# A change to a kernel

A Trainium2 kernel in Tile for eight cores. Each change is traced through the code before it is run; then its result is given, and at the end why.

## The inputs

From the reference program:

~~~python
kernel_name = 'mk_macaron_d1_jaxref_r8_7b8864'
_drawn_inputs = setup_float32
def setup_float32(seed: int=0):
    np.random.seed(seed)
    _w = jnp.asarray
    def _L0_attn_setup():
        import jax, jax.numpy as jnp
        import numpy as np
        B, S, E, H, G = (2, 256, 256, 16, 4)
        D = E // H
        key = jax.random.key(0)
        ks = jax.random.split(key, 7)
        scale = 1.0 / np.sqrt(E)
        x = jax.random.normal(ks[0], (B, S, E), dtype=jnp.float32)
        Wq = jax.random.normal(ks[1], (H, E, D), dtype=jnp.float32) * scale
        bq = jax.random.normal(ks[2], (H, D), dtype=jnp.float32) * 0.02
        Wk = jax.random.normal(ks[3], (G, E, D), dtype=jnp.float32) * scale
        bk = jax.random.normal(ks[4], (G, D), dtype=jnp.float32) * 0.02
        Wv = jax.random.normal(ks[5], (G, E, D), dtype=jnp.float32) * scale
        bv = jax.random.normal(ks[6], (G, D), dtype=jnp.float32) * 0.02
        return {'x': x, 'Wq': Wq, 'bq': bq, 'Wk': Wk, 'bk': bk, 'Wv': Wv, 'bv': bv}
    _L0_attn_in = _L0_attn_setup()
    def _L0_ffn_setup():
        import jax, jax.numpy as jnp
        import numpy as np
        H, I, E = (256, 512, 8)
        B, S = (2, 256)
        key = jax.random.key(0)
        ks = jax.random.split(key, 5)
        scale = 0.02
        return {'hidden_states': jax.random.normal(ks[0], (B, S, H), dtype=jnp.float32), 'router_w': jax.random.normal(ks[1], (H, E), dtype=jnp.float32) * scale, 'gate_w': jax.random.normal(ks[2], (E, H, I), dtype=jnp.float32) * scale, 'up_w': jax.random.normal(ks[3], (E, H, I), dtype=jnp.float32) * scale, 'down_w': jax.random.normal(ks[4], (E, I, H), dtype=jnp.float32) * scale}
    _L0_ffn_in = _L0_ffn_setup()
    _d = {'L0_attn_x': _L0_attn_in['x'], 'L0_attn_Wq': _L0_attn_in['Wq'], 'L0_attn_bq': _L0_attn_in['bq'], 'L0_attn_Wk': _L0_attn_in['Wk'], 'L0_attn_bk': _L0_attn_in['bk'], 'L0_attn_Wv': _L0_attn_in['Wv'], 'L0_attn_bv': _L0_attn_in['bv'], 'L0_ffn_router_w': _L0_ffn_in['router_w'], 'L0_ffn_gate_w': _L0_ffn_in['gate_w'], 'L0_ffn_up_w': _L0_ffn_in['up_w'], 'L0_ffn_down_w': _L0_ffn_in['down_w']}
    _x0 = _d['L0_attn_x']
    _d['L0_attn_x'] = jax.random.normal(jax.random.fold_in(jax.random.key(0), 1), (8, 256, 256), dtype=_x0.dtype)
    del _x0
    return _d
def setup_float32(seed=0):
    import zlib
    import numpy as np
    out = dict(_drawn_inputs(seed))
    spreads = {}
    factors = {'L0_attn_bq': 8.0,
     'L0_attn_bk': 8.0,
     'L0_ffn_router_w': 4.376,
     'L0_ffn_gate_w': 4.08,
     'L0_ffn_up_w': 4.045,
     'L0_ffn_down_w': 4.043}
    for name, (base, spread) in spreads.items():
        noise = np.random.default_rng([zlib.crc32(name.encode()), seed]).standard_normal(out[name].shape)
        drawn = base * np.exp(spread * noise) if base else spread * noise
        out[name] = jnp.asarray(drawn.astype(out[name].dtype))
    for name, factor in factors.items():
        out[name] = (out[name] * factor).astype(out[name].dtype)
    return out
def setup_inputs():
    return {k: jnp.asarray(v).astype(jnp.bfloat16) for k, v in setup_float32(0).items()}
~~~

## The kernel

This version passes the check below. Parts that the changes do not touch are left out, as marked.

~~~python
import concourse.bass as bass
from concourse import mybir
from concourse.libnrt import ArmIdentity, get_dma_mask_from_physical
from concourse.replica_groups import get_hbm_peer
F32 = mybir.dt.float32
F16 = mybir.dt.float16
BF = mybir.dt.bfloat16
U32 = mybir.dt.uint32
I32 = mybir.dt.int32
A = mybir.AluOpType
ACT = mybir.ActivationFunctionType
AX = mybir.AxisListType
E = mybir.EngineType
P = 128
CAP = 64
SCAP = 32
DEPTH = 4
NE = 8
def input_shard_spec():
    half = ("hbm", None, None)
    return {
        "L0_attn_x": (("core_a", "core_b", "hbm"), None, None),
        "L0_ffn_gate_w": half,
        "L0_ffn_up_w": half,
        "L0_ffn_down_w": half,
    }
def kernel(tc, ins, outs):
# ... lines 28 to 32 left out
    ) as pp:
        def pa(dt=F32, n=512, name="pa"):
            return pp.tile([P, n], dt, name=name, tag="pa", bufs=4)
        def pl(k, name="pl"):
            return pp.tile([P, 512], F32, name=name, tag=f"pl{k}", bufs=1)
        x0 = wp.tile([P, 2, 256], BF, name="x0")
        nc.sync.dma_start(out=x0[:], in_=x_d[0].rearrange("(t p) h -> p t h", p=P))
        rwb = wp.tile([P, 2, NE], BF, name="rwb")
        nc.scalar.dma_start(out=rwb[:], in_=ins["L0_ffn_router_w"].rearrange("(p j) e -> p j e", j=2))
        gate = [wp.tile([P, 4, 2, 512], BF, name=f"gate{k}") for k in range(2)]
        up = [wp.tile([P, 4, 2, 512], BF, name=f"up{k}") for k in range(2)]
        down = [wp.tile([P, 4, 4, 256], BF, name=f"down{k}") for k in range(2)]
        sync_dep = mybir.DependencyInfo(mybir.DependencyClass.Sync, mybir.DependencyReason.DATA)
        loads = []
        def load(out, in_):
            d = nc.sync.dma_start(out=out, in_=in_)
            if len(loads) >= DEPTH:
                tc.add_manual_dep(d.ins, loads[-DEPTH].ins.name, sync_dep, reason="pace")
            loads.append(d)
# ... lines 52 to 55 left out
        wqc = wp.tile([P, 16, 2, 16], BF, name="wqc")
        wkc = wp.tile([P, 4, 2, 16], BF, name="wkc")
        wv = wp.tile([P, 4, 2, 16], BF, name="wv")
# ... lines 59 to 61 left out
        bq4 = wp.tile([P, 4, 32], BF, name="bq4")
        bvr = wp.tile([P, 64], BF, name="bvr")
        onesf = wp.tile([P, P], F32, name="onesf")
        nc.vector.memset(onesf[:], 1.0)
        zer = wp.tile([P, 512], F16, name="zer")
        nc.vector.memset(zer[:], 0.0)
        mones = wp.tile([P, P], BF, name="mones")
        nc.vector.memset(mones[:], -1.0 / 256.0)
        ones16 = wp.tile([P, 256], F16, name="ones16")
        nc.vector.memset(ones16[:], 1.0)
        big16 = wp.tile([P, P], F16, name="big16")
        nc.gpsimd.memset(big16[:], 64.0)
        mhalf = wp.tile([P, 1], F32, name="mhalf")
        nc.gpsimd.memset(mhalf[:], -0.5)
        two16 = wp.tile([P, P], F16, name="two16")
        nc.gpsimd.memset(two16[:], 2.0)
        mean16 = wp.tile([P, P], F16, name="mean16")
        nc.gpsimd.memset(mean16[:], 1.0 / 128.0)
        epst = wp.tile([P, 1], F32, name="epst")
        nc.vector.memset(epst[:], 1e-5)
        def diag(dt, name):
            t = wp.tile([P, P], dt, name=name)
            nc.gpsimd.affine_select(
                out=t[:], in_=onesf[:], pattern=[[-1, P]], compare_op=A.is_equal, fill=0.0, base=0, channel_multiplier=1
            )
            return t
        idb = diag(BF, "idb")
        tri = wp.tile([P, P], F16, name="tri")
# ... lines 90 to 92 left out
        iota8 = wp.tile([P, NE], F32, name="iota8")
# ... lines 94 to 96 left out
        off8 = wp.tile([P, NE], F16, name="off8")
# ... lines 98 to 100 left out
        iota_l = wp.tile([P, 12, CAP], F16, name="iota_l")
        for lo, n in ((0, 8), (8, 4)):
# ... lines 103 to 111 left out
        iota = wp.tile([P, NE, CAP], F16, name="iota")
# ... lines 113 to 115 left out
        keep = wp.tile([P, 4, P], F16, name="keep")
# ... lines 117 to 121 left out
        tsel = wp.tile([P, 4, P], F16, name="tsel")
# ... lines 123 to 130 left out
        wq = wp.tile([P, 2, 4, 4, 32], BF, name="wq")
        wk = wp.tile([P, 2, 4, 32], BF, name="wk")
        nc.gpsimd.memset(wq[:], 0.0)
        nc.gpsimd.memset(wk[:], 0.0)
        kbd = wp.tile([P, 4, 256], F16, name="kbd")
        nc.gpsimd.memset(kbd[:], 0.0)
        vau = wp.tile([P, 2, 4, 17], F16, name="vau")
        nc.gpsimd.memset(vau[:], 1.0)
        def pad_attention_weights():
            for j in range(2):
                nc.gpsimd.tensor_copy(
                    out=wq[:, j, :, :, 0:16], in_=wqc[:].rearrange("p (g t) j d -> p j t g d", t=4)[:, j]
                )
                nc.gpsimd.tensor_copy(out=wk[:, j, :, 0:16], in_=wkc[:, :, j])
        rwf = wp.tile([P, 2, NE], F32, name="rwf")
        rwh = wp.tile([P, 2, NE], BF, name="rwh")
        rwl = wp.tile([P, 2, NE], BF, name="rwl")
        def prepare_router():
            ncs_ps = pa(name="ncs_ps")
            for j in range(2):
                nc.tensor.matmul(ncs_ps[:, 0:NE], lhsT=mones[:], rhs=rwb[:, j], start=j == 0, stop=j == 1)
            nc.vector.tensor_tensor(
                out=rwf[:], in0=rwb[:], in1=ncs_ps[:, 0:NE].unsqueeze(1).to_broadcast([P, 2, NE]), op=A.add
            )
            nc.vector.tensor_copy(out=rwh[:], in_=rwf[:])
            nc.vector.tensor_tensor(out=rwl[:], in0=rwf[:], in1=rwh[:], op=A.subtract)
        class Norm:
            def __init__(self, tag=""):
                self.st = sp.tile([P, 2, 6], F32, name=tag + "st")
                self.mv = sp.tile([P, 2, 2], F32, name=tag + "mv")
                self.lnv = sp.tile([P, 2], F32, name=tag + "lnv")
                self.rstd = sp.tile([P, 2], F32, name=tag + "rstd")
                self.xn = sp.tile([P, 2, 256], F16, name=tag + "xn")
            def bn(self, x, t):
                nc.vector.bn_stats(out=self.st[:, t], in_=x[:, t])
            def aggr(self, t):
                nc.vector.bn_aggr(out=self.mv[:, t], in_=self.st[:, t])
            def stats(self, x, t):
                self.bn(x, t)
                self.aggr(t)
            def scale(self, lo, hi):
                nc.scalar.activation(out=self.lnv[:, lo:hi], in_=self.mv[:, lo:hi, 1], func=ACT.Ln, bias=epst[:])
                nc.scalar.activation(out=self.rstd[:, lo:hi], in_=self.lnv[:, lo:hi], func=ACT.Exp, scale=-0.5)
            def scale_pool(self, t):
                vpe = sp.tile([P, 1], F32, name="vpe")
                nc.gpsimd.tensor_scalar(
                    out=vpe[:], in0=self.mv[:, t, 1:2], scalar1=1e-5, scalar2=None, op0=A.add
                )
                nc.gpsimd.tensor_tensor(out=self.rstd[:, t : t + 1], in0=vpe[:], in1=mhalf[:], op=A.pow)
            def on_pool(self, x, t):
                nc.gpsimd.tensor_scalar(
                    out=self.xn[:, t], in0=x[:, t], scalar1=self.mv[:, t, 0:1], scalar2=self.rstd[:, t : t + 1],
                    op0=A.subtract, op1=A.mult,
                )
            def on_dve(self, x, t):
                nc.vector.tensor_scalar(
                    out=self.xn[:, t], in0=x[:, t], scalar1=self.mv[:, t, 0:1], scalar2=self.rstd[:, t : t + 1],
                    op0=A.subtract, op1=A.mult,
                )
        def warm(wm, n, cols=512):
            for _ in range(n):
                nc.tensor.matmul(wm[:, 0:cols], lhsT=zer[:, 0:P], rhs=zer[:, 0:cols], start=True, stop=True)
        class Route:
            def __init__(self, x, xdt, ident, rws, nrm, split=False, tag=""):
                self.x, self.xdt, self.ident, self.rws, self.nrm, self.split = x, xdt, ident, rws, nrm, split
                self.cap = SCAP if split else CAP
                self.xT = sp.tile([P, 2, 2, P], xdt, name=tag + "xT")
                self.m8 = sp.tile([P, 2, 8], F32, name=tag + "m8")
                self.ix = sp.tile([P, 2, 8], U32, name=tag + "ix")
                self.oh = sp.tile([P, 2, NE], F16, name=tag + "oh")
                self.cj = sp.tile([P, 2, NE], F32, name=tag + "cj")
                self.code = sp.tile([P, 2], F32, name=tag + "code")
                self.disp = sp.tile([P, 2 + split, NE, self.cap], F16, name=tag + f"disp{self.cap}")
                self.dT = sp.tile([P, 2 + split, NE * self.cap // P, P], F16, name=tag + f"dT{self.cap}")
                self.over = sp.tile([P, NE], F16, name=tag + "over")
                self.lg, self.cd = {}, {}
            def room(self, lo, hi, ps=None):
                n = hi - lo
                ps = ps or pa(name="rt_ps")
                self.lg[lo] = ps[:, 0 : n * NE].rearrange("p (t e) -> p t e", t=n)
                self.cd[lo] = ps[:, 256 : 256 + n * NE].rearrange("p (t e) -> p t e", t=n)
            def transpose(self, t, ps, on_act):
                v = ps[:].bitcast(self.xdt)[:, 0:256].rearrange("p (j n) -> p j n", j=2)
                for j in range(2):
                    nc.tensor.transpose(v[:, j], self.x[:, t, bass.ds(j, P, step=2)], self.ident[:])
                if on_act:
                    nc.scalar.copy(out=self.xT[:, t], in_=v)
                else:
                    nc.vector.tensor_copy(out=self.xT[:, t], in_=v)
            def logits(self, lo, hi):
                terms = [(j, rw) for j in range(2) for rw in self.rws]
                for t in range(lo, hi):
                    for i, (j, rw) in enumerate(terms):
                        nc.tensor.matmul(
                            self.lg[lo][:, t - lo], lhsT=self.xT[:, t, j], rhs=rw[:, j], start=i == 0,
                            stop=i == len(terms) - 1,
                        )
            def pick(self, lo, hi):
                for t in range(lo, hi):
                    nc.vector.max(out=self.m8[:, t], in_=self.lg[lo][:, t - lo])
                for t in range(lo, hi):
                    nc.vector.max_index(out=self.ix[:, t], in_max=self.m8[:, t], in_values=self.lg[lo][:, t - lo])
                nc.vector.tensor_tensor(
                    out=self.oh[:, lo:hi], in0=iota8[:].unsqueeze(1).to_broadcast([P, hi - lo, NE]),
                    in1=self.ix[:, lo:hi, 0:1].to_broadcast([P, hi - lo, NE]), op=A.is_equal,
                )
            def rank(self, lo, hi):
                for t in range(lo, hi):
                    cd = self.cd[lo][:, t - lo]
                    nc.tensor.matmul(cd, lhsT=ones16[:, 0:P], rhs=off8[:], start=True, stop=False)
                    if t and self.split:
                        nc.tensor.matmul(cd, lhsT=mean16[:], rhs=self.over[:], start=False, stop=False)
                    elif t:
                        nc.tensor.matmul(cd, lhsT=ones16[:, 0:P], rhs=self.oh[:, 0], start=False, stop=False)
                    nc.tensor.matmul(cd, lhsT=tri[:], rhs=self.oh[:, t], start=False, stop=True)
            def codes(self, lo, hi):
                nc.vector.tensor_tensor(out=self.cj[:, lo:hi], in0=self.cd[lo], in1=self.oh[:, lo:hi], op=A.mult)
                nc.vector.tensor_reduce(out=self.code[:, lo:hi], in_=self.cj[:, lo:hi], axis=AX.X, op=A.add)
            def spill(self, ps):
                nc.tensor.matmul(ps[:, 0:NE], lhsT=ones16[:, 0:P], rhs=self.oh[:, 0], start=True, stop=True)
                nc.vector.tensor_scalar(
                    out=self.over[:], in0=ps[:, 0:NE], scalar1=float(-SCAP), scalar2=0.0, op0=A.add, op1=A.max
                )
            def spilled(self, eng):
                eng.tensor_scalar(
                    out=self.code[:, 0:1], in0=self.code[:, 0:1], scalar1=float(-SCAP), scalar2=None, op0=A.add
                )
                self.dispatch(2, 0, NE, 0, eng)
            def dispatch(self, k, lo, hi, t=None, eng=None):
                t = k if t is None else t
                (eng or nc.vector).tensor_scalar(
                    out=self.disp[:, k, lo:hi], in0=iota[:, lo:hi, 0 : self.cap], scalar1=self.code[:, t : t + 1],
                    scalar2=None, op0=A.is_equal,
                )
            def slots(self, hf, dst, act):
                ex = slice(hf * 4, hf * 4 + 4)
                ps = [pl(2 * hf + j, name=f"xs_ps{j}") for j in range(2)]
# ... lines 268 to 278 left out
            def slots_of(self, k, t, ps, start, stop):
                for j in range(2):
                    nc.tensor.matmul(
                        ps[j], lhsT=self.nrm.xn[:, t, bass.ds(j, P, step=2)], rhs=self.disp[:, k], start=start, stop=stop
                    )
            def back(self, t, on_act, ps=None):
                ps = ps or pa(F16, 1024, name="dT_ps")
                n = NE * self.cap // P
                d = self.disp[:, t].rearrange("p e c -> p (e c)")
                v = ps[:, 0 : n * P].rearrange("p (k n) -> p k n", k=n)
                for k in range(n):
                    nc.tensor.transpose(v[:, k], d[:, k * P : (k + 1) * P], id16[:])
                if on_act:
                    nc.scalar.copy(out=self.dT[:, t], in_=v)
                else:
                    nc.vector.tensor_copy(out=self.dT[:, t], in_=v)
            def prob(self):
                mlg = sp.tile([P, 2], F32, name="mlg")
                nc.vector.tensor_tensor(out=mlg[:], in0=self.m8[:, :, 0], in1=self.nrm.rstd[:], op=A.mult)
                th = sp.tile([P, 2], F32, name="th")
                nc.scalar.activation(out=th[:], in_=mlg[:], func=ACT.Tanh, scale=0.5)
                self.sc = sp.tile([P, 2], F32, name="sc")
                nc.vector.tensor_scalar(out=self.sc[:], in0=th[:], scalar1=1.0, scalar2=0.25, op0=A.add, op1=A.mult)
        def gate_up(i, src, col):
# ... lines 303 to 311 left out
            sg = sp.tile([P, 4, CAP], F32, name="sg", bufs=3)
            nc.scalar.activation(out=sg[:], in_=gu[:, 0], func=ACT.Silu)
            h = sp.tile([P, 4, CAP], F16, name="h", bufs=8)
            nc.vector.tensor_tensor(out=h[:], in0=sg[:], in1=gu[:, 1], op=A.mult)
            return h
        def ffn_down(k, dst, on_act, pairs):
            y_ps = pl(k, name=f"y_ps{k}")
            for c in range(4):
                for r, i, h in pairs:
                    nc.tensor.matmul(
                        y_ps[CAP * r : CAP * (r + 1), 0:256], lhsT=h[:, c], rhs=down[i // 4][:, i % 4, c], start=c == 0,
                        stop=c == 3,
                    )
            if on_act:
                nc.scalar.copy(out=dst[:], in_=y_ps[:, 0:256])
            else:
                nc.vector.tensor_copy(out=dst[:], in_=y_ps[:, 0:256])
        def gate_up2(i, src, ps=None):
            ps = ps or pa(name="gu_ps")
            gu = ps[:].rearrange("p (k e m c) -> p k e m c", k=2, e=2, m=4)
            for e in range(2):
                for k, w in ((0, gate), (1, up)):
                    for m in range(4):
                        for j in range(2):
                            nc.tensor.matmul(
                                gu[:, k, e, m], lhsT=w[(i + e) // 4][:, (i + e) % 4, j, m * P : (m + 1) * P],
                                rhs=src[:, j, (i + e) * SCAP : (i + e + 1) * SCAP], start=j == 0, stop=j == 1,
                            )
            sg = sp.tile([P, 2, 4, SCAP], F32, name="sg2", bufs=3)
            nc.scalar.activation(
                out=sg[:].rearrange("p e m c -> p (e m c)"), in_=ps[:, 0:256], func=ACT.Silu
            )
            h = sp.tile([P, 2, 4, SCAP], F16, name="h2", bufs=8)
            nc.vector.tensor_tensor(
                out=h[:].rearrange("p e m c -> p (e m c)"), in0=sg[:].rearrange("p e m c -> p (e m c)"),
                in1=ps[:, 256:512], op=A.mult,
            )
            return h
        def down2(b, hs, ps, dst, on_act):
            for c in range(4):
                for r in range(4):
                    nc.tensor.matmul(
                        ps[SCAP * r : SCAP * (r + 1), 0:256], lhsT=hs[r // 2][:, r % 2, c], rhs=down[b][:, r, c],
                        start=c == 0, stop=c == 3,
                    )
            if on_act:
                nc.scalar.copy(out=dst[:], in_=ps[:, 0:256])
            else:
                nc.vector.tensor_copy(out=dst[:], in_=ps[:, 0:256])
        def unpermute2(rt, parts, ps):
            terms = [(d, k, ys[k]) for d, ys in parts for k in range(2)]
            for n, (d, k, y) in enumerate(terms):
                nc.tensor.matmul(
                    ps[:, 0:256], lhsT=rt.dT[:, d, k], rhs=y[:], start=n == 0, stop=n == len(terms) - 1
                )
        def evacuate(dst, ps, act=(0, 1)):
            for j in range(2):
                if j in act:
                    nc.scalar.copy(out=dst[:, j], in_=ps[j])
                else:
                    nc.vector.tensor_copy(out=dst[:, j], in_=ps[j])
        def unpermute(rt, slots, first, o_ps=None):
            o_ps = o_ps or [pa(name="o_ps") for t in range(2)]
            for k, y in enumerate(slots, first):
                for t in range(2):
                    nc.tensor.matmul(o_ps[t][:, 0:256], lhsT=rt.dT[:, t, k], rhs=y[:], start=k == 0, stop=k == 3)
            return o_ps
        def combine(rt, o_ps, xo, t):
            nc.vector.scalar_tensor_tensor(
                out=xo[:, t], in0=o_ps[t][:, 0:256], scalar=rt.sc[:, t : t + 1], in1=rt.x[:, t], op0=A.mult, op1=A.add
            )
        def first_ffn(x, xo):
# ... lines 384 to 404 left out
            xs = [sp.tile([P, 2, 256], F16, name=f"xs{hf}") for hf in range(2)]
# ... lines 406 to 413 left out
            ys = [sp.tile([P, 256], F16, name=f"ys{k}") for k in range(4)]
# ... lines 415 to 440 left out
        class Wide:
            def __init__(self):
                self.rz = [wp.tile([P, 16], F32, name=f"rz{t}") for t in range(2)]
                self.bad = wp.tile([P, 2, 16], F16, name="bad")
                self.most = wp.tile([1, 3], I32, name="most")
            def sums(self, t):
                c = sp.tile([P, 16], F32, name="rzc")
                nc.gpsimd.tensor_scalar(
                    out=c[:], in0=self.rz[t][:], scalar1=1.0 / 60000.0, scalar2=512.0, op0=A.max, op1=A.min
                )
                d = sp.tile([P, 16], F32, name="rzd")
                nc.gpsimd.tensor_tensor(out=d[:], in0=c[:], in1=self.rz[t][:], op=A.subtract)
                nc.gpsimd.tensor_scalar(out=self.bad[:, t], in0=d[:], scalar1=0.0, scalar2=0.0, op0=A.is_equal, op1=A.is_equal)
            def count(self, ps, rt1, rt2):
                for t in range(2):
                    nc.tensor.matmul(ps[:, 0:NE], lhsT=ones16[:, 0:P], rhs=rt1.oh[:, t], start=t == 0, stop=t == 1)
# ... lines 457 to 469 left out
            def load(self, k):
                return nc.values_load(self.most[0:1, k : k + 1], min_val=0, max_val=16384)
        def more_slots(rt, xo, rounds):
            with tc.For_i(0, rounds, 1):
                nc.vector.tensor_scalar(out=rt.code[:], in0=rt.code[:], scalar1=float(-SCAP), scalar2=None, op0=A.add)
                xs = sp.tile([P, 2, 256], F16, name="mxs")
                ps = [pl(j, name="mxs_ps")[:, 0:256] for j in range(2)]
                for d in (2, 1):
                    rt.dispatch(d, 0, NE, d % 2)
                    rt.slots_of(d, d % 2, ps, d == 2, d == 1)
                    rt.back(d, True, pl(1 + d, name="mdT_ps")[:].bitcast(F16))
                evacuate(xs, ps)
                ys = []
                for b in range(2):
                    hs = [gate_up2(4 * b + 2 * k, xs, pl(k, name="mgu")) for k in range(2)]
                    y = sp.tile([P, 256], F16, name="mys")
                    down2(b, hs, pl(2 + b, name="my_ps"), y, True)
                    ys.append(y)
                for d in (2, 1):
# ... lines 489 to 494 left out
        def wide_path(xs, xo):
            x = wp.tile([P, 2, 256], F32, name="wx")
            xnT = wp.tile([P, 2, 256], F16, name="wxnT")
            negm = wp.tile([P, P], F32, name="negm")
# ... lines 499 to 503 left out
            def norm():
                nrm = Norm("w")
                for t in range(2):
                    nrm.stats(x, t)
                nrm.scale(0, 2)
                for t in range(2):
                    nrm.on_dve(x, t)
                for t in range(2):
                    tp = pa(F16, 1024, name="tp")
                    tv = tp[:, 0:256].rearrange("p (j n) -> p j n", j=2)
                    for j in range(2):
                        nc.tensor.transpose(tv[:, j], nrm.xn[:, t, bass.ds(j, P, step=2)], id16[:])
                    nc.vector.tensor_copy(out=xnT[:, :, t * P : (t + 1) * P], in_=tv)
                return nrm
            def ffn(acc):
                rt = Route(x, F32, idf, (rwf,), norm(), tag="w")
                rt.room(0, 2)
                for t in range(2):
                    rt.transpose(t, pl(t, name="xT_ps"), True)
                rt.logits(0, 2)
                rt.pick(0, 2)
                rt.prob()
                oh = sp.tile([P, 2, 12], F32, name="ohw")
                for t in range(2):
                    for lo, n in ((0, 8), (8, 4)):
                        nc.vector.tensor_scalar(
                            out=oh[:, t, lo : lo + n], in0=rt.oh[:, t, 0:n], scalar1=rt.sc[:, t : t + 1], scalar2=None,
                            op0=A.mult,
                        )
                w = sp.tile([P, 2, NE], F32, name="ww")
                for t in range(2):
                    nc.gpsimd.tensor_copy(out=w[:, t], in_=oh[:, t, bass.ds(nc.gpsimd.snap((pid_pool % 2) * 4), NE)])
                if acc is not x:
                    nc.vector.tensor_copy(out=acc[:], in_=x[:])
                for hf in range(2):
                    with tc.For_i(0, 4, 1) as i:
                        h = sp.tile([P, 4, 256], F16, name="wh")
                        for m in range(4):
                            gu = [pl(k, name="wgu") for k in range(2)]
                            for k, ww in enumerate((gate[hf], up[hf])):
                                for j in range(2):
                                    nc.tensor.matmul(
                                        gu[k][:, 0:256], lhsT=ww[:, bass.ds(i, 1), j, m * P : (m + 1) * P],
                                        rhs=xnT[:, j], start=j == 0, stop=j == 1,
                                    )
                            sg = sp.tile([P, 256], F32, name="wsg")
                            nc.scalar.activation(out=sg[:], in_=gu[0][:, 0:256], func=ACT.Silu)
                            nc.vector.tensor_tensor(out=h[:, m], in0=sg[:], in1=gu[1][:, 0:256], op=A.mult)
                        for t in range(2):
                            y = pl(2 + t, name="wy")
                            for c in range(4):
                                nc.tensor.matmul(
                                    y[:, 0:256], lhsT=h[:, c, t * P : (t + 1) * P], rhs=down[hf][:, bass.ds(i, 1), c],
                                    start=c == 0, stop=c == 3,
                                )
                            nc.vector.scalar_tensor_tensor(
                                out=acc[:, t], in0=y[:, 0:256], scalar=w[:, t, bass.ds(i + 4 * hf, 1)], in1=acc[:, t],
                                op0=A.mult, op1=A.add,
                            )
            def attention():
                norm()
                with tc.For_i(0, 4, 1) as g:
# ... lines 566 to 570 left out
                    for n in range(2):
                        dst = kv[:, 256 + 16 * n : 272 + 16 * n]
                        nc.tensor.matmul(dst, lhsT=ones16[:, 0:P], rhs=bvr[:, bass.ds(g * 16, 16)], start=True, stop=False)
                        for j in range(2):
                            nc.tensor.matmul(
                                dst, lhsT=xnT[:, j, n * P : (n + 1) * P], rhs=wv[:, bass.ds(g, 1), j], start=False, stop=j == 1
                            )
                    kT = sp.tile([16, 256], F32, name="wkT")
                    nc.vector.tensor_copy(out=kT[:], in_=kv[0:16, 0:256])
                    v = sp.tile([P, 2, 16], F16, name="wvv")
                    nc.vector.tensor_copy(out=v[:], in_=kv[:, 256:288].rearrange("p (n d) -> p n d", n=2))
                    for t in range(4):
                        q_ps = pl(0, name="wq_ps")
                        for n in range(2):
                            dst = q_ps[0:16, n * P : (n + 1) * P]
                            nc.tensor.matmul(dst, lhsT=bq4[:, bass.ds(g, 1), 0:16], rhs=tsel[:, t], start=True, stop=False)
                            for j in range(2):
# ... lines 588 to 591 left out
                        qT = sp.tile([16, 256], F32, name="wqT")
                        nc.vector.tensor_copy(out=qT[:], in_=q_ps[0:16, 0:256])
                        for n in range(2):
# ... lines 595 to 599 left out
                            s = sp.tile([P, 256], F32, name="wsc")
# ... lines 601 to 605 left out
                            nm = sp.tile([P, 2], F32, name="wnm")
                            nc.vector.tensor_reduce(out=nm[:, 0:1], in_=s[:, 0:keys], axis=AX.X, op=A.max)
                            nc.vector.tensor_scalar(
                                out=nm[:, 1:2], in0=nm[:, 0:1], scalar1=-0.25, scalar2=None, op0=A.mult
                            )
                            pr = sp.tile([P, 256], F16, name="wpr")
                            z = sp.tile([P, 2], F32, name="wz")
# ... lines 613 to 620 left out
                            pT = sp.tile([P, 256], F16, name="wpT")
# ... lines 622 to 632 left out
            ffn(x)
            attention()
            ffn(x)
            nc.vector.tensor_copy(out=xo[:], in_=x[:])
        def middle(rt1, o_ps, x, xo, rt2):
# ... lines 638 to 642 left out
            xnT = sp.tile([P, 2, 256], F16, name="xnT")
            qT = sp.tile([P, 2, 4, P], F16, name="qT")
            kT = sp.tile([P, 2, P], F16, name="kT")
            tv = {}
            def biases(n):
                nc.tensor.matmul(
                    qv[n], lhsT=bq4[:].rearrange("p g d -> p (g d)"), rhs=tsel[:], start=True, stop=False
                )
            def turn(t):
                tp = pa(F16, 1024, name="tp")
                tv[t] = tp[:, 0:256].rearrange("p (j n) -> p j n", j=2)
                for j in range(2):
                    nc.tensor.transpose(tv[t][:, j], nrm.xn[:, t, bass.ds(j, P, step=2)], id16[:])
            def turned(t):
                nc.scalar.copy(out=xnT[:, :, t * P : (t + 1) * P], in_=tv[t])
# ... lines 658 to 674 left out
            def k_block(g, n):
                nc.vector.tensor_copy(
                    out=kbd[32 * g : 32 * g + 32, g, n * P : (n + 1) * P], in_=kT[32 * g : 32 * g + 32, n]
                )
            def keys(n):
                nc.vector.tensor_copy(out=kT[:, n], in_=kv[n][0])
                k_block(0, n)
            def values(n):
                nc.vector.tensor_copy(out=vau[:, n, :, 0:16], in_=kv[n][1])
                for g in range(1, 4):
                    k_block(g, n)
# ... lines 686 to 690 left out
            def score(g, kt, qt):
                sps[g, kt, qt] = s = pa(name="s")
                nc.tensor.matmul(
                    s[:], lhsT=kbd[:, g, kt * P : (kt + 1) * P], rhs=qT[:, qt].rearrange("p t n -> p (t n)"), start=True,
                    stop=True,
                )
            def soften(g, kt, qt):
                p = sp.tile([P, 4, P], F16, name="p", bufs=6)
                nc.scalar.activation(
                    out=p[:].rearrange("p t n -> p (t n)"), in_=sps[g, kt, qt][:], func=ACT.Exp, scale=0.25
                )
                return p
            def causal(p):
                nc.vector.tensor_tensor(out=p[:], in0=p[:], in1=keep[:], op=A.mult)
            rz = wide.rz
            tmp = [sp.tile([P, 16, 16], F32, name=f"tmp{t}") for t in range(2)]
            def finish(t, src, lo, hi):
                ov = src.rearrange("p (h d) -> p h d", d=17)
                c = slice(lo * 16, hi * 16)
                nc.vector.reciprocal(out=rz[t][:, lo:hi], in_=ov[:, :, 16])
                nc.vector.tensor_tensor(
                    out=tmp[t][:, lo:hi], in0=ov[:, :, 0:16], in1=rz[t][:, lo:hi].unsqueeze(2).to_broadcast([P, hi - lo, 16]),
                    op=A.mult,
                )
                nc.vector.tensor_tensor(
                    out=xo[:, t, c], in0=tmp[t][:, lo:hi].rearrange("p h d -> p (h d)"), in1=x[:, t, c], op=A.add
                )
            biases(0)
            biases(1)
            warm(wm, 4)
            combine(rt1, o_ps, x, 0)
            nrm.stats(x, 0)
# ... lines 723 to 741 left out
            def attend0(g):
                for t in range(4):
                    nc.tensor.matmul(pvv[0][:, g, t], lhsT=p[g][:, t], rhs=vau[:, 0, g], start=True, stop=True)
# ... lines 745 to 766 left out
            finish(0, pv[0][:, 0:272], 0, 16)
            wide.sums(0)
            def attend1(g):
                dst = lastv if g == 3 else pvv[1][:, g]
                for t in range(4):
                    nc.tensor.matmul(dst[:, t], lhsT=pc[g][:, t], rhs=vau[:, 1, g], start=True, stop=False)
                    nc.tensor.matmul(dst[:, t], lhsT=pb[g][:, t], rhs=vau[:, 0, g], start=False, stop=True)
            for g in range(1, 4):
                pc[g] = soften(g, 1, 1)
                causal(pc[g])
                if g == 3:
                    rt2.pick(0, 1)
# ... lines 779 to 790 left out
                if g == 2:
                    rt2.room(0, 1, pl(1, name="rt_ps"))
                    rt2.logits(0, 1)
                    wm = pl(0, name="wm")
                    warm(wm, 1)
            nc.scalar.preload_act_table_set("silu_and_others")
            finish(1, pv[1][:, 0:204], 0, 12)
            attend1(3)
            rt2.rank(0, 1)
            rt2.spill(pl(0, name="spill"))
            finish(1, last, 12, 16)
            wide.sums(1)
        def second_ffn(rt1, rt):
            nrm, x = rt.nrm, rt.x
            xs = [sp.tile([P, 2, 256], F16, name=f"xs{t}") for t in range(2)]
            ys = [[sp.tile([P, 256], F16, name=f"ys{t}{b}") for b in range(2)] for t in range(2)]
            hs = [[], []]
            o_ps = {}
            def gu(t, k):
                hs[t].append(gate_up2(2 * k, xs[t]))
            def dn(t, b, on_act):
                down2(b, hs[t][2 * b : 2 * b + 2], pl(2 * t + b, name="y_ps"), ys[t][b], on_act)
            def un(t, parts):
                o_ps[t] = pa(name="o_ps")
                unpermute2(rt, parts, o_ps[t])
            rt.transpose(1, pl(0, name="xT_ps"), True)
            rt.codes(0, 1)
            rt.dispatch(0, 0, NE)
            nrm.stats(x, 1)
            nrm.scale_pool(1)
            nrm.on_pool(x, 1)
            rt.spilled(nc.gpsimd)
            ps = pa(name="xs_ps")
            ps = [ps[:, j * 256 : (j + 1) * 256] for j in range(2)]
            rt.slots_of(0, 0, ps, True, True)
            evacuate(xs[0], ps)
            rt.room(1, 2)
            rt.logits(1, 2)
            rt.back(0, True)
            gu(0, 0)
            rt.pick(1, 2)
            rt.rank(1, 2)
            rt.codes(1, 2)
            rt.dispatch(1, 0, NE)
            gu(0, 1)
            ps = [pl(2 + j, name="xs_ps")[:, 0:256] for j in range(2)]
            rt.slots_of(2, 0, ps, True, False)
            rt.slots_of(1, 1, ps, False, True)
            evacuate(xs[1], ps, (0,))
            gu(0, 2)
            rt.back(2, True)
            rt.back(1, True)
            gu(0, 3)
            rt.prob()
            wide.count(pl(3, name="cnt_ps"), rt1, rt)
            dn(0, 0, True)
            gu(1, 0)
            dn(0, 1, True)
            gu(1, 1)
            gu(1, 2)
            gu(1, 3)
            dn(1, 0, True)
            most = wide.load(0)
            dn(1, 1, False)
            un(0, [(0, ys[0]), (2, ys[1])])
            un(1, [(1, ys[1])])
            return most, o_ps
        wide = Wide()
        x1 = wp.tile([P, 2, 256], F32, name="x1")
        x2 = wp.tile([P, 2, 256], F32, name="x2")
        x3 = wp.tile([P, 2, 256], BF, name="x3")
        xr = wp.tile([P, 2, 256], F16, name="xr")
        yr = [wp.tile([P, 256], F16, name=f"yr{i}") for i in range(2)]
        ev = [wp.tile([P, 8, 256], BF, name=f"ev{t}") for t in range(2)]
# ... lines 865 to 868 left out
            def to_peer(*moves):
                for arm in tc.SwitchCoreId([E.Pool], n=128):
                    peer = get_hbm_peer(arm.pa)
                    for dst, src, sem in moves:
                        cc.remote_dma(
                            dst, src, remote_sem=sem, pid=peer.peer_pid, routing_id=peer.peer_routing_id,
                            dma_engine_mask=peer.peer_dma_mask,
                        )
# ... lines 877 to 920 left out
~~~

## The check

Each version is built for the chip and then run in the instruction-level simulator with its race detector on. The run must end, and the outputs must be finite and agree with the reference within bounds. A version can fail by a data race, a semaphore race, a deadlock, NaN or inf, wrong values, a read of memory that it has not written, or a refusal by the build. The simulator fills memory that was never written with NaN and refuses most reads of bytes that still belong to an earlier tile. Tile gives a tile its slot at its first write; tiles of one tag take their slots in the order in which the code first writes them, while other ready work may be reordered; a deadlock over slots is found when the kernel is built.

## Change 1, to the kernel above

~~~diff
--- before.py
+++ after.py
@@ -226,14 +226,20 @@
                             stop=i == len(terms) - 1,
                         )
             def pick(self, lo, hi):
+                for _ in self.picking(lo, hi):
+                    pass
+            def picking(self, lo, hi):
                 for t in range(lo, hi):
                     nc.vector.max(out=self.m8[:, t], in_=self.lg[lo][:, t - lo])
+                yield
                 for t in range(lo, hi):
                     nc.vector.max_index(out=self.ix[:, t], in_max=self.m8[:, t], in_values=self.lg[lo][:, t - lo])
+                yield
                 nc.vector.tensor_tensor(
                     out=self.oh[:, lo:hi], in0=iota8[:].unsqueeze(1).to_broadcast([P, hi - lo, NE]),
                     in1=self.ix[:, lo:hi, 0:1].to_broadcast([P, hi - lo, NE]), op=A.is_equal,
                 )
+                yield
             def rank(self, lo, hi):
                 for t in range(lo, hi):
                     cd = self.cd[lo][:, t - lo]
@@ -251,14 +257,14 @@
                 nc.vector.tensor_scalar(
                     out=self.over[:], in0=ps[:, 0:NE], scalar1=float(-SCAP), scalar2=0.0, op0=A.add, op1=A.max
                 )
-            def spilled(self, eng):
-                eng.tensor_scalar(
+            def spilled(self):
+                nc.vector.tensor_scalar(
                     out=self.code[:, 0:1], in0=self.code[:, 0:1], scalar1=float(-SCAP), scalar2=None, op0=A.add
                 )
-                self.dispatch(2, 0, NE, 0, eng)
-            def dispatch(self, k, lo, hi, t=None, eng=None):
+                self.dispatch(2, 0, NE, 0)
+            def dispatch(self, k, lo, hi, t=None):
                 t = k if t is None else t
-                (eng or nc.vector).tensor_scalar(
+                nc.vector.tensor_scalar(
                     out=self.disp[:, k, lo:hi], in0=iota[:, lo:hi, 0 : self.cap], scalar1=self.code[:, t : t + 1],
                     scalar2=None, op0=A.is_equal,
                 )
@@ -341,6 +347,8 @@
             nc.scalar.activation(
                 out=sg[:].rearrange("p e m c -> p (e m c)"), in_=ps[:, 0:256], func=ACT.Silu
             )
+            return sg, ps
+        def product2(sg, ps):
             h = sp.tile([P, 2, 4, SCAP], F16, name="h2", bufs=8)
             nc.vector.tensor_tensor(
                 out=h[:].rearrange("p e m c -> p (e m c)"), in0=sg[:].rearrange("p e m c -> p (e m c)"),
@@ -481,7 +489,7 @@
                 evacuate(xs, ps)
                 ys = []
                 for b in range(2):
-                    hs = [gate_up2(4 * b + 2 * k, xs, pl(k, name="mgu")) for k in range(2)]
+                    hs = [product2(*gate_up2(4 * b + 2 * k, xs, pl(k, name="mgu"))) for k in range(2)]
                     y = sp.tile([P, 256], F16, name="mys")
                     down2(b, hs, pl(2 + b, name="my_ps"), y, True)
                     ys.append(y)
@@ -507,17 +515,17 @@
                     nrm.stats(x, t)
                 nrm.scale(0, 2)
                 for t in range(2):
-                    nrm.on_dve(x, t)
+                    nrm.on_pool(x, t)
                 for t in range(2):
-                    tp = pa(F16, 1024, name="tp")
+                    tp = pl(3, name="tp")[:].bitcast(F16)
                     tv = tp[:, 0:256].rearrange("p (j n) -> p j n", j=2)
                     for j in range(2):
                         nc.tensor.transpose(tv[:, j], nrm.xn[:, t, bass.ds(j, P, step=2)], id16[:])
-                    nc.vector.tensor_copy(out=xnT[:, :, t * P : (t + 1) * P], in_=tv)
+                    nc.scalar.copy(out=xnT[:, :, t * P : (t + 1) * P], in_=tv)
                 return nrm
-            def ffn(acc):
+            def ffn():
                 rt = Route(x, F32, idf, (rwf,), norm(), tag="w")
-                rt.room(0, 2)
+                rt.room(0, 2, pl(2, name="rt_ps"))
                 for t in range(2):
                     rt.transpose(t, pl(t, name="xT_ps"), True)
                 rt.logits(0, 2)
@@ -526,29 +534,31 @@
                 oh = sp.tile([P, 2, 12], F32, name="ohw")
                 for t in range(2):
                     for lo, n in ((0, 8), (8, 4)):
-                        nc.vector.tensor_scalar(
+                        nc.gpsimd.tensor_scalar(
                             out=oh[:, t, lo : lo + n], in0=rt.oh[:, t, 0:n], scalar1=rt.sc[:, t : t + 1], scalar2=None,
                             op0=A.mult,
                         )
                 w = sp.tile([P, 2, NE], F32, name="ww")
                 for t in range(2):
                     nc.gpsimd.tensor_copy(out=w[:, t], in_=oh[:, t, bass.ds(nc.gpsimd.snap((pid_pool % 2) * 4), NE)])
-                if acc is not x:
-                    nc.vector.tensor_copy(out=acc[:], in_=x[:])
                 for hf in range(2):
                     with tc.For_i(0, 4, 1) as i:
                         h = sp.tile([P, 4, 256], F16, name="wh")
-                        for m in range(4):
+                        for m in range(0, 4, 2):
                             gu = [pl(k, name="wgu") for k in range(2)]
                             for k, ww in enumerate((gate[hf], up[hf])):
-                                for j in range(2):
-                                    nc.tensor.matmul(
-                                        gu[k][:, 0:256], lhsT=ww[:, bass.ds(i, 1), j, m * P : (m + 1) * P],
-                                        rhs=xnT[:, j], start=j == 0, stop=j == 1,
-                                    )
-                            sg = sp.tile([P, 256], F32, name="wsg")
-                            nc.scalar.activation(out=sg[:], in_=gu[0][:, 0:256], func=ACT.Silu)
-                            nc.vector.tensor_tensor(out=h[:, m], in0=sg[:], in1=gu[1][:, 0:256], op=A.mult)
+                                for n in range(2):
+                                    for j in range(2):
+                                        nc.tensor.matmul(
+                                            gu[k][:, n * 256 : (n + 1) * 256],
+                                            lhsT=ww[:, bass.ds(i, 1), j, (m + n) * P : (m + n + 1) * P],
+                                            rhs=xnT[:, j], start=j == 0, stop=j == 1,
+                                        )
+                            sg = sp.tile([P, 512], F32, name="wsg")
+                            nc.scalar.activation(out=sg[:], in_=gu[0][:], func=ACT.Silu)
+                            nc.vector.tensor_tensor(
+                                out=h[:, m : m + 2].rearrange("p m n -> p (m n)"), in0=sg[:], in1=gu[1][:], op=A.mult
+                            )
                         for t in range(2):
                             y = pl(2 + t, name="wy")
                             for c in range(4):
@@ -557,7 +567,7 @@
                                     start=c == 0, stop=c == 3,
                                 )
                             nc.vector.scalar_tensor_tensor(
-                                out=acc[:, t], in0=y[:, 0:256], scalar=w[:, t, bass.ds(i + 4 * hf, 1)], in1=acc[:, t],
+                                out=x[:, t], in0=y[:, 0:256], scalar=w[:, t, bass.ds(i + 4 * hf, 1)], in1=x[:, t],
                                 op0=A.mult, op1=A.add,
                             )
             def attention():
@@ -576,21 +586,23 @@
                                 dst, lhsT=xnT[:, j, n * P : (n + 1) * P], rhs=wv[:, bass.ds(g, 1), j], start=False, stop=j == 1
                             )
                     kT = sp.tile([16, 256], F32, name="wkT")
-                    nc.vector.tensor_copy(out=kT[:], in_=kv[0:16, 0:256])
+                    nc.scalar.copy(out=kT[:], in_=kv[0:16, 0:256])
                     v = sp.tile([P, 2, 16], F16, name="wvv")
-                    nc.vector.tensor_copy(out=v[:], in_=kv[:, 256:288].rearrange("p (n d) -> p n d", n=2))
-                    for t in range(4):
+                    nc.scalar.copy(out=v[:], in_=kv[:, 256:288].rearrange("p (n d) -> p n d", n=2))
+                    with tc.For_i(0, 4, 1) as t:
                         q_ps = pl(0, name="wq_ps")
                         for n in range(2):
                             dst = q_ps[0:16, n * P : (n + 1) * P]
-                            nc.tensor.matmul(dst, lhsT=bq4[:, bass.ds(g, 1), 0:16], rhs=tsel[:, t], start=True, stop=False)
+                            nc.tensor.matmul(
+                                dst, lhsT=bq4[:, bass.ds(g, 1), 0:16], rhs=tsel[:, bass.ds(t, 1)], start=True, stop=False
+                            )
                             for j in range(2):
                                 nc.tensor.matmul(
                                     dst, lhsT=wqc[:, bass.ds(g * 4 + t, 1), j], rhs=xnT[:, j, n * P : (n + 1) * P],
                                     start=False, stop=j == 1,
                                 )
                         qT = sp.tile([16, 256], F32, name="wqT")
-                        nc.vector.tensor_copy(out=qT[:], in_=q_ps[0:16, 0:256])
+                        nc.scalar.copy(out=qT[:], in_=q_ps[0:16, 0:256])
                         for n in range(2):
                             keys = (n + 1) * P
                             s_ps = pl(1, name="ws")
@@ -605,7 +617,7 @@
                             )
                             nm = sp.tile([P, 2], F32, name="wnm")
                             nc.vector.tensor_reduce(out=nm[:, 0:1], in_=s[:, 0:keys], axis=AX.X, op=A.max)
-                            nc.vector.tensor_scalar(
+                            nc.gpsimd.tensor_scalar(
                                 out=nm[:, 1:2], in0=nm[:, 0:1], scalar1=-0.25, scalar2=None, op0=A.mult
                             )
                             pr = sp.tile([P, 256], F16, name="wpr")
@@ -630,9 +642,10 @@
                                 out=x[:, n, cols], in0=o_ps[:, 0:16], scalar=z[:, 1:2], in1=x[:, n, cols], op0=A.mult,
                                 op1=A.add,
                             )
-            ffn(x)
-            attention()
-            ffn(x)
+            with tc.For_i(0, 2, 1) as layer:
+                ffn()
+                with tc.If(layer == 0):
+                    attention()
             nc.vector.tensor_copy(out=xo[:], in_=x[:])
         def middle(rt1, o_ps, x, xo, rt2):
             nrm, nrm2 = Norm(), rt2.nrm
@@ -708,13 +721,16 @@
                 ov = src.rearrange("p (h d) -> p h d", d=17)
                 c = slice(lo * 16, hi * 16)
                 nc.vector.reciprocal(out=rz[t][:, lo:hi], in_=ov[:, :, 16])
+                yield
                 nc.vector.tensor_tensor(
                     out=tmp[t][:, lo:hi], in0=ov[:, :, 0:16], in1=rz[t][:, lo:hi].unsqueeze(2).to_broadcast([P, hi - lo, 16]),
                     op=A.mult,
                 )
+                yield
                 nc.vector.tensor_tensor(
                     out=xo[:, t, c], in0=tmp[t][:, lo:hi].rearrange("p h d -> p (h d)"), in1=x[:, t, c], op=A.add
                 )
+                yield
             biases(0)
             biases(1)
             warm(wm, 4)
@@ -764,7 +780,8 @@
             attend0(2)
             score(1, 0, 1)
             attend0(3)
-            finish(0, pv[0][:, 0:272], 0, 16)
+            for _ in finish(0, pv[0][:, 0:272], 0, 16):
+                pass
             wide.sums(0)
             def attend1(g):
                 dst = lastv if g == 3 else pvv[1][:, g]
@@ -774,8 +791,6 @@
             for g in range(1, 4):
                 pc[g] = soften(g, 1, 1)
                 causal(pc[g])
-                if g == 3:
-                    rt2.pick(0, 1)
                 if g < 3:
                     score(g + 1, 1, 1)
                 attend1(g - 1)
@@ -794,20 +809,25 @@
                     wm = pl(0, name="wm")
                     warm(wm, 1)
             nc.scalar.preload_act_table_set("silu_and_others")
-            finish(1, pv[1][:, 0:204], 0, 12)
             attend1(3)
+            fa, fb, pick = finish(1, pv[1][:, 0:204], 0, 12), finish(1, last, 12, 16), rt2.picking(0, 1)
+            for step in (fa, pick, fa, fb, pick, fa, fb, pick, fb):
+                next(step)
+            warm(wm, 4)
             rt2.rank(0, 1)
             rt2.spill(pl(0, name="spill"))
-            finish(1, last, 12, 16)
-            wide.sums(1)
         def second_ffn(rt1, rt):
             nrm, x = rt.nrm, rt.x
             xs = [sp.tile([P, 2, 256], F16, name=f"xs{t}") for t in range(2)]
             ys = [[sp.tile([P, 256], F16, name=f"ys{t}{b}") for b in range(2)] for t in range(2)]
             hs = [[], []]
             o_ps = {}
-            def gu(t, k):
+            def gu(t, k, whole=True):
                 hs[t].append(gate_up2(2 * k, xs[t]))
+                if whole:
+                    multiply(t, k)
+            def multiply(t, k):
+                hs[t][k] = product2(*hs[t][k])
             def dn(t, b, on_act):
                 down2(b, hs[t][2 * b : 2 * b + 2], pl(2 * t + b, name="y_ps"), ys[t][b], on_act)
             def un(t, parts):
@@ -818,8 +838,9 @@
             rt.dispatch(0, 0, NE)
             nrm.stats(x, 1)
             nrm.scale_pool(1)
-            nrm.on_pool(x, 1)
-            rt.spilled(nc.gpsimd)
+            wide.sums(1)
+            wm = pl(1, name="wm")
+            warm(wm, 1)
             ps = pa(name="xs_ps")
             ps = [ps[:, j * 256 : (j + 1) * 256] for j in range(2)]
             rt.slots_of(0, 0, ps, True, True)
@@ -827,11 +848,14 @@
             rt.room(1, 2)
             rt.logits(1, 2)
             rt.back(0, True)
-            gu(0, 0)
             rt.pick(1, 2)
+            gu(0, 0, False)
             rt.rank(1, 2)
+            rt.spilled()
             rt.codes(1, 2)
+            nrm.on_dve(x, 1)
             rt.dispatch(1, 0, NE)
+            multiply(0, 0)
             gu(0, 1)
             ps = [pl(2 + j, name="xs_ps")[:, 0:256] for j in range(2)]
             rt.slots_of(2, 0, ps, True, False)
~~~

### Trace

1. The diff, hunk by hunk.
 - `pick` becomes a driver over the generator `picking` (m8, ix, oh).
 - `spilled` and `dispatch` lose `eng` and run on Vector (code, disp).
 - `gate_up2` returns `sg, ps`; a new `product2` does the multiply (tags sg2, h2); `more_slots` composes the two.
 - wide `norm`: `on_pool`, `tp` on tag pl3, ScalarE copy. wide `ffn`: `acc` dropped, logits on pl2, `oh` on Pool, pl0/pl1 used at full 512 columns, `wsg` doubled.
 - wide `attention`: ScalarE copies, `t` becomes a runtime loop, `nm[:, 1:2]` on Pool. The layers become a two-trip loop with an `If`.
 - `finish` becomes a generator; the tail of `middle` interleaves it with `picking` and adds `warm(wm, 4)`.
 - `second_ffn`: `wide.sums(1)`, a new `wm` on pl1, later `spilled`, `on_dve` and `multiply`.

2. Generators: does every instruction get emitted? `for step in (fa, pick, fa, fb, pick, fa, fb, pick, fb): next(step)` holds fa three times, pick three times, fb three times. `finish` has three instructions each followed by a yield, and `picking` has three stages likewise. The third `next` reaches the third yield, so reciprocal, multiply and add are all emitted for columns 0:12 and 12:16, and max, max_index and is_equal for t=0. No StopIteration arises, since no fourth call is made. `finish(0, ...)` is drained by a for loop, and so is `pick`.

3. Order in that tail. fb reads `last`, written by `attend1(3)`, which now precedes it. pick reads `lg[0]`, written by `rt2.logits(0, 1)` at g == 2. `rank` reads `oh[:, 0]`, written by the third pick step before it. The two finishes write `rz[1]`, `tmp[1]` and `xo[:, 1]` in disjoint ranges.

4. Does `warm(wm, 4)` write a pl0 tile that has already given its slot away? `wm = pl(0, name="wm")` is first written at g == 2. The next printed pl0 tile is `spill`, after the new warm. `last` cannot be on pl0: in the earlier version `spill` was written while `last` was still to be read by `finish(1, last, 12, 16)`, which one slot could not allow. The omitted lines of the g == 3 trip are not visible and are not guessed at. On the printed lines the order is wm, wm again, then spill; the spill waits only for TensorE writes.

5. The new `wm = pl(1)` in `second_ffn`. Tag pl1 holds `rt_ps` from `rt2.room(0, 1, pl(1, ...))`, with lg at columns 0:8 and cd at 256:264. Its last reader is `rt.codes(0, 1)`, printed before the wm write. That reader needs `rank(0, 1)`, earlier on TensorE, so no cycle forms. The later user, `y_ps` for t=0, b=1, is pl(1) and waits for the warm matmul alone.

6. pa slots (four) with `gu(0, 0, False)`. First writes run xs_ps, rt_ps, dT_ps, gu_ps(0,0), gu_ps(0,1). The fifth needs xs_ps's slot, freed by `evacuate(xs[0], ps)`. After that, rt_ps is last read by `codes(1, 2)`, dT_ps by its ScalarE copy, gu_ps(0,0) by `multiply(0, 0)`. All are emitted before gu(0,1), so each release has its accessor ahead of the waiter. `sg2` has 3 slots and holds one tile early; `h2` has 8. The list holds `(sg, ps)` at index 0 until `hs[t][k] = product2(*hs[t][k])`; gu(0,1) then appends at index 1. `dn(0, 0)` finds two h tiles.

7. Values in `second_ffn`. `dispatch(0, 0, NE)` reads code[:, 0] before `spilled` subtracts 32, and `spilled` writes disp[:, 2] before `slots_of(2, 0, ...)`. `codes(1, 2)` writes only column 1. `nrm.on_dve(x, 1)` needs mv from `stats` and rstd from `scale_pool`, both earlier; its first reader is `slots_of(1, 1, ...)`, later. The logits use raw x through xT, so they do not need xn. `wide.sums(1)` reads rz[1] after both finishes and writes bad[:, 1] before `wide.count`. Tile draws the Pool-to-Vector edges.

8. wide `norm` and `ffn`. `pl(3)[:].bitcast(F16)` is [P, 1024] in a 2 KiB bank; the t=1 transposes wait for the t=0 ScalarE copy. ScalarE may read PSUM of any dtype per the Trainium skill's page "PSUM — Partial Sum Buffer", and its output is SBUF. Pool's `oh` takes rt.oh and rt.sc, both SBUF, so the PSUM ban does not bite. Each `gu[k]` carries two groups: n=0 runs j=0,1 to completion, then n=1 starts in the same bank. That page says `first_mm` clears bits and not data, so columns 0:255 stand. m takes 0 and 2, and `h[:, m : m + 2]` fills 0:1 then 2:3. 512 fp32 fills exactly one bank. Growth in wsg is 1 KiB per slot.

9. wide `attention`. Is `tsel[:, bass.ds(t, 1)]`, [P, 1, P], acceptable against a 2-D dst? `rhs=wv[:, bass.ds(g, 1), j]`, [P, 1, 16], already meets a 2-D dst in the passing loop, and the element counts agree: 128. `wqc[:, bass.ds(g * 4 + t, 1), j]` runs 0 to 15 of 16. Pool's `nm` write is SBUF to SBUF after the Vector reduction. Uses of t in the omitted lines are not visible.

10. The layer loop: `ffn` on trips 0 and 1, attention on trip 0 only, which equals the former ffn, attention, ffn. `x` was already updated in place, since both calls passed `x` as acc, so the dropped copy was dead. The back edge is a full barrier. `layer == 0` inside `tc.If` depends on the builder turning it into a comparison; the documented example uses `<`, and nothing printed contradicts it. Three nested loops take registers, a small build risk.

11. Forecast: no fault found. The riskiest new access is `warm(wm, 4)` on the old pl0 tile, closed by `spill` being the next printed pl0 writer after it; the register-driven nesting in the wide path is the remaining builder risk. The version should pass.

Verdict before the run: it passes the check (chance of passing: 83 in 100).

### Result

The version passed the check.

## Why change 1 passed

A near version deadlocked:

~~~text
concourse.bass_interp.DeadlockException: Deadlock detected!
Tile tp_3509 (needed by I-3484, BassTileLoopBlock from kernel.py::645) is waiting for a slot of tag 'pa' of pool 'ps' (bufs=4); only 2 of that tag's slots are held (by o_ps_3192, o_ps_3197), but this control-flow block can't start until as many are free as its body uses.
If the tiles on a line above must be live at the same time, raise bufs= for their tag or give some of them another tag.
Core 0, ins I-3767, InstTensorCopy from kernel.py::649 deadlocked waiting for instruction I-3608, InstTensorScalarPtr from kernel.py::569 to complete in instruction I-3767
[cut]
~~~

From that version to this one:

~~~diff
--- before.py
+++ after.py
@@ -518,5 +518,5 @@
                     nrm.on_pool(x, t)
                 for t in range(2):
-                    tp = pa(F16, 1024, name="tp")
+                    tp = pl(3, name="tp")[:].bitcast(F16)
                     tv = tp[:, 0:256].rearrange("p (j n) -> p j n", j=2)
                     for j in range(2):
@@ -526,5 +526,5 @@
             def ffn():
                 rt = Route(x, F32, idf, (rwf,), norm(), tag="w")
-                rt.room(0, 2)
+                rt.room(0, 2, pl(2, name="rt_ps"))
                 for t in range(2):
                     rt.transpose(t, pl(t, name="xT_ps"), True)
~~~

The place where this change could most easily break is the new `with tc.For_i(0, 2, 1) as layer:` around `ffn()` and `attention()`. It pulls the PSUM tiles of `norm` and `ffn` inside a loop block. Before the change, `norm()` and the wide logits stood outside every loop printed in `wide_path`; the lines that call `wide_path` are left out.

The message gives the deciding rule: a block "can't start until as many are free as its body uses". Tag `pa` has `bufs=4`, and two of its slots are held by `o_ps_3192` and `o_ps_3197`. These are likely the pair that `un(t, parts)` allocates with `o_ps[t] = pa(name="o_ps")` and `second_ffn` returns, so they are still live when the wide path starts. That leaves two free, and the near version's body asks for more through `tp = pa(F16, 1024, name="tp")` and `rt.room(0, 2)`, whose default is `pa(name="rt_ps")`.

The lines that keep it right are `tp = pl(3, name="tp")[:].bitcast(F16)` and `rt.room(0, 2, pl(2, name="rt_ps"))`. They take these tiles out of `pa`. The near version differs only in these two places, and it stopped on that tag.

In the passing body, `tp`, `rt_ps` and `wy` follow one another on `pl2` and `pl3`, each read before the next tile's first write.

On a chip. No chip run of this version is shown, and a pass in the simulator leaves that open.

The trace in hindsight. The forecast was right, but no step closed the deciding risk. Step 8 checked that the `pl3` tile fits its bank and that the copies order it, yet did not ask why it had left `pa`. Step 10 checked the loop's values and registers, not the slots its body needs. Step 6 counted `pa` only in `second_ffn`, and step 11 named the `warm(wm, 4)` access as riskiest.



Steps 4 and 9 leave out-of-print lines open: the rest of the g == 3 trip and the other uses of `t`. The result settles, for the build and for the paths that the simulator ran, that these cause no failure, that `layer == 0` is accepted by `tc.If`, and that three nested loops build.

To carry over. When straight-line code is moved into a Tile loop or `If` whose body does not use the tiles that stay live across the block, count for each tag the slots its body uses for tiles first written in it against those left free by these live tiles, since the block needs them all before it starts.
